# A change to a kernel

A Trainium2 kernel in raw Bass. Each change is traced through the code before it is run; then its result is given, and at the end why.

## The inputs

From the reference program:

~~~python
kernel_name = 'mk_gnn_preln_d2_gnn_r8_f19c20'
~~~

The reference program's inputs, by name, type and shape:

~~~text
x: float32 [6250, 128]
src: int32 [206250]
dst: int32 [206250]
edge_attr_64: float32 [206250, 64]
L0_gnn_W1: float32 [128, 128]
L0_gnn_b1: float32 [128]
L0_gnn_W2: float32 [128, 128]
L0_gnn_b2: float32 [128]
L1_gnn_u: float32 [64, 64]
L1_gnn_w1: float32 [256, 256]
L1_gnn_b1: float32 [256]
L1_gnn_w2: float32 [256, 256]
L1_gnn_b2: float32 [256]
L1_gnn_w3: float32 [256, 128]
L1_gnn_b3: float32 [128]
~~~

## The kernel

This version passes the check below. Parts that the changes do not touch are left out, as marked.

~~~python
import itertools
from contextlib import ExitStack
import concourse.bass as bass
from concourse import mybir
ALU = mybir.AluOpType
ACT = mybir.ActivationFunctionType
AX = mybir.AxisListType
F32 = mybir.dt.float32
F16 = mybir.dt.float16
I32 = mybir.dt.int32
I16 = mybir.dt.int16
P = 128
N, F = 6250, 128
E = 206250
HI = -(-N // P)
NP = HI * P
# ... lines 17 to 29 left out
NB = NG // BG
BN = BG * GN
# ... lines 32 to 51 left out
EF = 64
HOT = AQ * AC * AW + EF - AW
# ... lines 54 to 67 left out
AROUNDS = -(-NP // AW)
assert OVER % AC == 0 and 0 < OVER < AE and TURNS * AQ * AU == AT and AU % AS == 0
def build(nc, x, src, dst, attr, W1, b1, W2, b2, u, w1, c1, w2, c2, w3, c3, out):
    with ExitStack() as top:
        def sb(name, shape, dt, ctx=top):
            return ctx.enter_context(nc.sbuf_tensor(name, shape, dt))
        def ps(name, shape, ctx):
            return ctx.enter_context(nc.psum_tensor(name, shape, F32))
        def sem(name, ctx=top):
            return ctx.enter_context(nc.semaphore(name))
        def scratch(name, shape, dt):
            return nc.dram_tensor(name, shape, dt, kind="Internal").ap()
# ... lines 80 to 86 stand in the diff
        pstart = sb("pstart", [TP, FETCHES], F32)
        pcode = sb("pcode", [TP, FETCHES], F32)
# ... lines 89 to 95 left out
        W1_sb = sb("W1_sb", [P, F], F32)
        agg = sb("agg", [2 * EF, NP + AW], F32)
# ... lines 98 to 123 left out
        def inverse_root(ch, y, root, d, t):
            ch.link(nc.vector.reciprocal(y, root))
            ch.link(nc.vector.tensor_tensor(t, y, y, ALU.mult))
            ch.link(nc.vector.tensor_tensor(t, t, d, ALU.mult))
# ... lines 128 to 149 left out
        TB = 4
        BATCH = [(k, min(TB, HI - k)) for k in range(0, HI, TB)]
# ... lines 152 to 163 left out
        g_all = sb("g_all", [P, HI, 2, F], F16)
        g_hi, g_lo = g_all[:, :, 0, :], g_all[:, :, 1, :]
        operand_ctx = top.enter_context(ExitStack())
        scaled = sb("scaled", [P, 2, GB, F], F32, operand_ctx)
        gap = sb("gap", [P, 6 * F], F32, operand_ctx)
        h = sb("h", [P, HI, F], F32, operand_ctx)
        with ExitStack() as ph:
# ... lines 171 to 192 left out
            most_i = sb("most_i", [1, 1], I32, ph)
            rnd = sb("rnd", [1, 1], F32, ph)
# ... lines 195 to 202 stand in the diff
            hi_n = sb("hi_n", [TP, FETCHES, PN], I32, ph)
            turn_n = sb("turn_n", [TP, FETCHES, PN], F32, ph)
# ... lines 205 to 207 left out
            arows = sb("arows", [P, AU, AQ, AC, EF], F32, ph)
# ... lines 209 to 215 left out
            tp = ps("tp1", [P, 2, 512], ph)
            agg_p = ps("agg_p", [P, AS, 512], ph)
            heads_p = agg_p[:, :, :].rearrange("p b n -> p (b n)")
# ... lines 219 to 230 stand in the diff
            s_const = sem("s_const", ph)
            s_codes = sem("s_codes", ph)
# ... lines 233 to 257 left out
            s_shift = sem("s_shift", ph)
            s_w = sem("s_w1", ph)
# ... lines 260 to 271 left out
            s_norm_p = sem("s_norm_p", ph)
            s_norm = sem("s_norm", ph)
# ... lines 274 to 288 left out
            def _(sp):
# ... lines 290 to 338 left out
                sp.wait_ge(s_w, 32)
            @block.gpsimd
            def _(pool):
# ... lines 342 to 381 left out
                nc.gpsimd.tensor_scalar(sdis[:, :], dis[:, :], SC1, 0.0, ALU.mult, ALU.add).then_inc(s_sdis, 1)
# ... lines 383 to 401 left out
            def _(dve):
# ... lines 403 to 411 left out
                def add_unit(r, i, k):
# ... lines 413 to 416 left out
                    for q in range(AQ):
                        dve.wait_ge(s_moved, n * AQ + (q + AS * AQ))
                        nc.vector.tensor_tensor(agg[:, bass.ds(at[q], AW)], agg[:, bass.ds(at[q], AW)],
                                                agg_p[:, k % AS, q * EF:q * EF + AW], ALU.add).then_inc(s_moved, 1)
# ... lines 421 to 425 left out
                nc.vector.tensor_scalar(ident[:, :], rel[:, :], 0.0, None, ALU.is_equal).then_inc(s_iota, 1)
# ... lines 427 to 435 left out
                nc.vector.tensor_scalar(tgt[:, :], tgt[:, :], -0.5, None, ALU.add).then_inc(s_heads_b, 1)
# ... lines 437 to 451 left out
                for n in range(UNITS_A):
# ... lines 453 to 463 left out
                    elif m == 7:
# ... lines 465 to 468 left out
                        nc.vector.tensor_scalar(var[:, :], mean_var[:, :, 1], EPS, None, ALU.add).then_inc(s_var, 1)
                    elif m == 19:
                        dve.wait_ge(s_root, 1)
                        inverse_root(ch, rstd[:, :], root[:, :], var[:, :], tmp[:, :])
                        nc.vector.scalar_tensor_tensor(out=shift[:, :], in0=mean_var[:, :, 0], scalar=-1.0,
                                                       in1=rstd[:, :], op0=ALU.mult, op1=ALU.mult).then_inc(s_shift, 1)
# ... lines 475 to 482 left out
                    elif m == 8:
                        dve.wait_ge(s_w, 32)
                        nc.vector.tensor_tensor(square[:, :], W1_sb[:, :], W1_sb[:, :], ALU.mult).then_inc(s_square, 1)
# ... lines 486 to 501 left out
                    elif m == 20:
                        dve.wait_ge(s_recounted, HI)
                        ch.link(nc.vector.tensor_scalar(cnt2[:, :], sign2[:, :], 0.5, SR / 2.0, ALU.mult, ALU.add))
                        nc.vector.scalar_tensor_tensor(out=cnt[:, 0:HI], in0=cnt[:, 0:HI], scalar=float(SR),
                                                       in1=cnt2[:, :], op0=ALU.mult, op1=ALU.add).then_inc(s_first, 1)
                    elif m == 22:
# ... lines 508 to 511 left out
                        nc.vector.tensor_scalar(deg[:, :], deg[:, :], 1.0, 1.0, ALU.add, ALU.max).then_inc(s_var, 1)
# ... lines 513 to 537 left out
                    elif m == 21:
                        dve.wait_ge(s_norm, 1)
# ... lines 540 to 552 left out
                with dve.If(rounds > 1):
                    with dve.Fori(1, rounds) as r:
                        nc.vector.tensor_scalar(iota_w[:, :], iota_w[:, :], float(AW), None, ALU.add).then_inc(s_turn, 1)
                        nc.vector.tensor_scalar(base_i[:, :], base_i[:, :], AW, NP, ALU.add, ALU.min).then_inc(s_turn, 1)
# ... lines 557 to 566 left out
            def _(act):
# ... lines 568 to 593 left out
                act.dma_start(W1_sb[:, :], W1).then_inc(s_w, 16)
                with nc.allow_non_contiguous_dma(reason="a bias, one element per partition"):
                    act.dma_start(b1_sb[:, :], b1.rearrange("(p a) -> p a", a=1)).then_inc(s_w, 16)
                for f, (t, c, n) in enumerate(AFILL):
                    act.wait_ge(s_aturned, f + 1)
                    nc.scalar.copy(relT[:, t:AT:2, c:c + n].rearrange("p q c -> p c q"),
# ... lines 600 to 609 left out
                nc.scalar.activation(root[:, :], var[:, :], ACT.Sqrt).then_inc(s_root, 1)
                act.wait_ge(s_norm_p, 1)
                nc.scalar.activation(norm[:, :], norm_p[:, :], ACT.Sqrt).then_inc(s_norm, 1)
                act.wait_ge(s_shift, 1)
                for i, (k, n) in enumerate(BATCH):
                    for c in range(k, k + n):
# ... lines 616 to 626 stand in the diff
                    if i == 2:
                        act.wait_ge(s_pads, 2)
# ... lines 629 to 636 left out
                def scale(q):
# ... lines 638 to 640 left out
                    for c in range(n):
                        ins = nc.scalar.activation(scaled[:, q % 2, c, :], h[:, k + c, :], ACT.Identity,
                                                   scale=sdis[:, k + c:k + c + 1])
                    ins.then_inc(s_scaled, 1)
                    act.wait_ge(s_scaled, q + 1)
                    nc.scalar.copy(g_hi[:, k:k + n, :], scaled[:, q % 2, 0:n, :]).then_inc(s_hi, 1)
                act.wait_ge(s_stored, 48)
                act.wait_ge(s_sdis, 1)
# ... lines 649 to 655 stand in the diff
                def sum_unit(r, i, k):
                    n = (r * TURNS + i) * AU + k
# ... lines 658 to 660 left out
                    for q in range(AQ):
                        for c in range(AC):
                            e = (q * AC + c) * AW
                            t = c % 2 * EF
                            ins = nc.tensor.matmul(agg_p[t:t + EF, k % AS, q * EF:(q + 1) * EF], arows[:, k, q, c, :],
                                                   hot[:, k % AS, e:e + EF], start=(c < 2), stop=(c >= AC - 2))
                    ins.then_inc(s_summed, 1)
                pe.wait_ge(s_iota, 3)
                for f, (t, c, n) in enumerate(AFILL):
# ... lines 670 to 672 left out
                    for k in range(n):
                        ins = nc.tensor.transpose(tp[:, f % 2, k * AH:(k + 1) * AH],
                                                  arel[:, t, :].rearrange("q (p c) -> q c p", c=AC)[:, c + k, :],
                                                  ident[0:AH, 0:AH])
                    ins.then_inc(s_aturned, 1)
                for t in range(2):
                    nc.tensor.transpose(last_p[:, t * AH:(t + 1) * AH], arel[:, t, AE - 1:AE], ident[0:AH, 0:AH]
# ... lines 680 to 686 left out
                for n in range(UNITS_A):
                    sum_unit(0, n // AU, n % AU)
                    m = n - 2 * AU
                    if m == 9:
                        pe.wait_ge(s_square, 2)
                        nc.tensor.matmul(norm_p[:, :], square[:, :], ones_p[:, :], start=True, stop=True
# ... lines 693 to 698 stand in the diff
                        nc.tensor.matmul(next_p[:, :], corner[:, :], cnt[:, 1:HI + 1], start=False, stop=True
                                         ).then_inc(s_small_p, 2)
                        nc.tensor.transpose(firstT_p[:, :], cnt[:, 0:HI], ident[:, :]).then_inc(s_small_p, 1)
                    elif m == 23:
                        pe.wait_ge(s_next, 1)
                        nc.tensor.transpose(nextT_p[:, :], next_sb[:, :], ident[:, :]).then_inc(s_small_p, 1)
                    elif m == 25:
                        pe.wait_ge(s_dis, 1)
                        pe.wait_ge(s_mxT, 1)
                        nc.tensor.transpose(disT_p[:, :], dis[:, :], ident[:, :]).then_inc(s_small_p, 1)
                        nc.tensor.transpose(mx_p[:, :], mxT[:, :], ident[0:HI, 0:HI]).then_inc(s_small_p, 1)
                    elif m == 28:
                        pe.wait_ge(s_startT, 16)
                        pe.wait_ge(s_disT, 1)
                        nc.tensor.transpose(start_p[:, :], startT[:, 0:TP * PN:PN], ident[0:FETCHES, 0:FETCHES]
# ... lines 714 to 722 left out
        GP, GN4 = BN // 4, 4
        TURN = [NB - 2, NB - 1] + list(range(NB - 2))
# ... lines 725 to 727 left out
        M1, M2 = w1.shape[1] // P, w2.shape[1] // P
        assert M1 == M2 and DONE[NB] == HI
        KU = F + EF
        HALVES = [(range(i, i + GN4 // 2), slice(i * GP, (i + GN4 // 2) * GP)) for i in range(0, GN4, GN4 // 2)]
# ... lines 732 to 737 left out
        total = sb("total", [P, NP], F32)
        g2 = total[:, :].bitcast(F16).rearrange("p (c s f) -> p c s f", s=2, f=F)
        total2 = g_all[:, :, :, :].rearrange("p c s f -> p (c s f)").bitcast(F32)
        h0 = ql_1[:, :, :, :, :].rearrange("p h k s t -> p h (k s t)").rearrange("p h (c f) -> p h c f", f=F)
        uv = sb("uv", [P, 2, 4, F], F32)
# ... lines 743 to 746 left out
        z1 = sb("z1", [P, M1, BN], F32)
        a1 = sb("a1", [P, M1, BN], F32)
        z2 = sb("z2", [P, M2, BN], F32)
        a2 = sb("a2", [P, M2, BN], F32)
        hT = sb("hT2", [P, BN], F32)
        yT = sb("yT", [P, BN], F32)
# ... lines 753 to 765 stand in the diff
        u_sb = sb("u_sb", [EF, 1], F32)
        c1_sb = sb("c1_sb", [P, M1], F32)
# ... lines 768 to 775 stand in the diff
        with ExitStack() as ph:
            loops_set = sem("loops_set", ph)
            win_p = ps("win_p", [P, 4, 512], ph)
            dense_p = ps("dense_p", [P, 2, 512], ph)
            code_p = ps("code_p", [P, 2, 2, TP], ph)
            lin_p = ps("lin_p", [P, 4, F], ph)
# ... lines 782 to 784 left out
            y_p = win_p[0:GP, 0, 0:GN4 * F].rearrange("p (k f) -> p k f", f=F)
            half_p = [code_p[:, 0, :, :].rearrange("p k w -> p (k w)"), dense_p[:, 0, 0:BN // 2]]
            ylast_p = [lin_p[0:GP, 0:GN4 // 2, :],
                       dense_p[0:GP, 1, 0:GN4 // 2 * F].rearrange("p (k f) -> p k f", f=F)]
            s_w = sem("s_w2", ph)
# ... lines 790 to 793 left out
            s_c1 = sem("s_c1", ph)
            s_pad = sem("s_pad2", ph)
            turned = sem("turned", ph)
# ... lines 797 to 809 left out
            small_ready = [sem(f"small_ready{h}", ph) for h in range(2)]
            stored = [sem(f"stored{h}", ph) for h in range(2)]
            xh_ready = sem("xh_ready", ph)
            across_ready = [sem(f"across_ready{h}", ph) for h in range(2)]
            joined = sem("joined", ph)
            h_halved = sem("h_halved", ph)
# ... lines 816 to 835 left out
            s_chain = sem("s_chain", ph)
            s_stage = sem("s_stage", ph)
# ... lines 838 to 844 stand in the diff
                eng.sem_inc(s_stage, 1)
                eng.wait_ge(s_stage, 5 * n)
            class Rounds:
                def __init__(self, layer):
                    self.layer = layer
                    self.turned = sem(f"turned_r{layer}", ph)
# ... lines 851 to 863 left out
                def gpsimd(self, pool, rounds):
                    def fetch(r, i, h):
                        gate(pool, self.turned, r * NB + i * 2 + (h + 1))
# ... lines 867 to 869 left out
                    def next_round(r):
                        nc.gpsimd.tensor_scalar(start_1[:, :], start_1[:, :], float(P), float(E), ALU.add, ALU.min
# ... lines 872 to 958 left out
                def tensor(self, pe, rounds, g):
                    def turn_codes(r, b, h):
# ... lines 961 to 965 left out
                        ins.then_inc(self.turned, 1)
# ... lines 967 to 997 left out
                    pe.sem_inc(self.turned, 2)
# ... lines 999 to 1017 left out
            def _(sp):
                def load_weights():
                    sp.dma_start(W_sb[:, :], W2).then_inc(s_w, 16)
                    sp.dma_start(w1a[:, :], w1[0:F, :]).then_inc(s_w, 16)
                    for t in range(2):
                        sp.dma_start(w1b[t * EF:(t + 1) * EF, :], w1[F:KU, :]).then_inc(s_w, 16)
                    sp.dma_start(w1u[:, :], w1[KU:KU + EF, :]).then_inc(s_w, 16)
# ... lines 1025 to 1030 stand in the diff
                        sp.dma_start(b2_row[:, :], b2.rearrange("(a n) -> a n", a=1).to_broadcast([P, F])
                                     ).then_inc(s_w, 16)
                        sp.dma_start(c3_sb[:, :], c3.rearrange("(p a) -> p a", a=1)).then_inc(s_vec, 16)
                        sp.dma_start(c2_sb[:, :], c2.rearrange("(m p) -> p m", p=P)).then_inc(s_vec, 16)
                def load_x(e):
                    b, h = TURN[e], e % 2
                    n = (min((b + 1) * BN, N) - b * BN) // GP
                    sp.dma_start(xt[0:GP, h, 0:n, :],
                                 x[b * BN:b * BN + n * GP, :].rearrange("(k p) f -> p k f", p=GP)
                                 ).then_inc(small_ready[h], 16)
                    if n < GN4:
# ... lines 1042 to 1051 stand in the diff
                        sp.wait_ge(joined, e - 1)
                    else:
                        sp.wait_ge(lo_ready, NB)
                    for t in range(2):
                        sp.dma_start(across[t * EF:(t + 1) * EF, h, :],
                                     agg[(1 - t) * EF:(2 - t) * EF, b * BN:(b + 1) * BN]
                                     ).then_inc(across_ready[h], 16)
                def small_loads(e):
# ... lines 1060 to 1068 stand in the diff
                        next_stage(sp, n)
                    load_weights()
                    for e in range(NB):
                        load_across(e)
                        small_loads(e)
                with sp.Else():
                    load_x(0)
                    load_x(1)
# ... lines 1077 to 1085 stand in the diff
                    load_across(1)
                    for e in range(2, NB):
                        sp.wait_ge(dense2_done, e - 1)
                        sp.wait_ge(saved[TURN[e] % 2], 16 * (TURN[e] // 2 + 1))
                        sp.dma_start(adj[:, e % 2, :, :], adj_d[:, :, TURN[e] * BN:(TURN[e] + 1) * BN]
                                     ).then_inc(adj_ready[e % 2], 16)
                        small_loads(e)
                        load_across(e)
                sp.wait_ge(s_vec, 16 * 2)
# ... lines 1095 to 1105 stand in the diff
                    b, h = TURN[e], e % 2
                    n = (min((b + 1) * BN, N) - b * BN) // GP
                    if e == NB - 1:
                        for i, (ks, cols) in enumerate(HALVES):
                            pool.wait_ge(y_added, e + i + 1)
                            pool.dma_start(out[b * BN + cols.start:b * BN + cols.stop, :]
                                           .rearrange("(k p) f -> p k f", p=GP),
                                           xt[0:GP, h, ks[0]:ks[-1] + 1, :]).then_inc(stored[h], 16)
                        return
                    pool.wait_ge(y_added, e + 1)
                    pool.dma_start(out[b * BN:b * BN + n * GP, :].rearrange("(k p) f -> p k f", p=GP),
                                   xt[0:GP, h, 0:n, :]).then_inc(stored[h], 16)
                    if n < GN4:
                        pool.dma_start(out[b * BN + n * GP:N, :], xt[0:N - b * BN - n * GP, h, n, :]
# ... lines 1120 to 1139 left out
                with pool.Else():
# ... lines 1141 to 1144 left out
                    for b in range(2, NB):
                        pool.wait_ge(turned, b - 1)
# ... lines 1147 to 1159 left out
                            pcode[:, b * 2:b * 2 + 2].unsqueeze(2).to_broadcast([TP, 2, P - PN]), ALU.subtract
                        ).then_inc(relative1, 1)
# ... lines 1162 to 1167 stand in the diff
                def vectors():
                    nc.vector.tensor_scalar(scale_own[:, :], dis[:, :], inv[:, 0:1], None, ALU.mult).then_inc(s_ident, 1)
                    nc.vector.tensor_scalar(scale_next[:, :], dis[:, :], scale2[:, 0:1], None, ALU.mult
                                            ).then_inc(s_ident, 1)
                def small_vectors():
                    dve.wait_ge(s_small, 1)
                    dve.wait_ge(s_w, 16 * W_LOADS)
# ... lines 1175 to 1180 stand in the diff
                    dve.wait_ge(lin1_done, t + 1)
                    dve.wait_ge(s_ident, VECTORS)
# ... lines 1183 to 1185 left out
                    for k in range(DONE[t + 1] - c):
                        ins = nc.vector.scalar_tensor_tensor(
                            out=uv[:, t % 2, k, :], in0=lin_p[:, k, :], scalar=scale_own[:, c + k:c + k + 1],
                            in1=b1_row[:, :], op0=ALU.mult, op1=ALU.add)
# ... lines 1190 to 1195 left out
                def join(e):
                    b, h = TURN[e], e % 2
                    dve.wait_ge(across_ready[h], 32 * (e // 2 + 1))
                    nc.vector.tensor_tensor(agg[:, b * BN:(b + 1) * BN], agg[:, b * BN:(b + 1) * BN],
                                            across[:, h, :], ALU.add).then_inc(joined, 1)
                def finish_halves(e, h):
# ... lines 1202 to 1204 left out
                    for z, a, z_ready, a_ready in ((z1, a1, z1_ready, a1_ready), (z2, a2, z2_ready, a2_ready)):
                        for i, (ks, cols) in enumerate(HALVES):
                            for q in range(M1):
                                dve.wait_ge(z_ready, (e + i) * M1 + (q + 1))
                                nc.vector.scalar_tensor_tensor(out=a[:, q, cols], in0=z[:, q, cols], scalar=SLOPE,
                                                               in1=z[:, q, cols], op0=ALU.mult, op1=ALU.max
                                                               ).then_inc(a_ready, 1)
                    for i, (ks, cols) in enumerate(HALVES):
                        dve.wait_ge(y_done, e + i + 1)
                        of = slice(ks[0], ks[-1] + 1)
                        nc.vector.tensor_tensor(xt[0:GP, h, of, :], xt[0:GP, h, of, :], ylast_p[i], ALU.add
                                                ).then_inc(y_added, 1)
                def finish(e):
                    b, h = TURN[e], e % 2
                    step = [0]
                    def link(ins):
                        step[0] += 1
# ... lines 1222 to 1228 stand in the diff
                        ins = nc.vector.scalar_tensor_tensor(
                            out=hl[0:GP, k, :], in0=lin_p[0:GP, k, :], scalar=scale_out[0:GP, b * 4 + k:b * 4 + k + 1],
                            in1=b2_row[0:GP, :], op0=ALU.mult, op1=ALU.add).then_inc(t_ready, 1)
                    dve.wait_ge(t_ready, (e + 1) * GN4)
                    dve.wait_ge(xh_ready, e + 1)
                    link(nc.vector.scalar_tensor_tensor(out=xt[0:GP, h, :, :], in0=hl[0:GP, :, :], scalar=0.0,
                                                        in1=xt[0:GP, h, :, :], op0=ALU.max, op1=ALU.add))
                    for k in range(GN4):
                        step[0] += 1
                        nc.vector.bn_stats(stats[0:GP, k, :], xt[0:GP, h, k, :]).then_inc(s_chain, 1)
                    dve.wait_ge(s_chain, e * CHAIN + step[0])
                    for k in range(GN4):
# ... lines 1241 to 1243 left out
                    nc.vector.tensor_scalar(var[0:GP, :], mean_var[0:GP, :, 1], EPS, None, ALU.add
                                            ).then_inc(var_ready, 1)
                    dve.wait_ge(root_ready, e + 1)
                    link(nc.vector.reciprocal(rstd[0:GP, :], root[0:GP, :]))
                    link(nc.vector.tensor_tensor(tmp[0:GP, :], rstd[0:GP, :], rstd[0:GP, :], ALU.mult))
                    link(nc.vector.tensor_tensor(tmp[0:GP, :], tmp[0:GP, :], var[0:GP, :], ALU.mult))
                    link(nc.vector.tensor_scalar(tmp[0:GP, :], tmp[0:GP, :], -0.5, 1.5, ALU.mult, ALU.add))
                    link(nc.vector.tensor_tensor(rstd[0:GP, :], rstd[0:GP, :], tmp[0:GP, :], ALU.mult))
                    nc.vector.scalar_tensor_tensor(out=shift[0:GP, :], in0=mean_var[0:GP, :, 0], scalar=-1.0,
                                                   in1=rstd[0:GP, :], op0=ALU.mult, op1=ALU.mult
# ... lines 1254 to 1259 left out
                    for z, a, z_ready, a_ready in ((z1, a1, z1_ready, a1_ready), (z2, a2, z2_ready, a2_ready)):
                        for q in range(M1):
                            dve.wait_ge(z_ready, e * M1 + (q + 1))
                            nc.vector.scalar_tensor_tensor(out=a[:, q, :], in0=z[:, q, :], scalar=SLOPE,
                                                           in1=z[:, q, :], op0=ALU.mult, op1=ALU.max
# ... lines 1265 to 1268 left out
                    nc.vector.tensor_tensor(xt[0:GP, h, :, :], xt[0:GP, h, :, :], y_p[:, :, :], ALU.add
                                            ).then_inc(y_added, 1)
                nc.vector.memset(xt[:, 1, GN4 - 1, :], 0.0).then_inc(s_pad, 1)
                nc.vector.tensor_copy(ident16[:, :], ident[:, :]).then_inc(s_ident, 1)
# ... lines 1273 to 1322 left out
            def _(act):
                def take_codes(b):
                    act.wait_ge(turned, b + 1)
# ... lines 1326 to 1331 left out
                def take_block(b):
                    act.wait_ge(dense_done, b + 1)
                    nc.scalar.copy(total[:, b * BN:(b + 1) * BN], dense_p[:, b % 2, 0:BN]).then_inc(taken, 1)
                def high(t):
# ... lines 1336 to 1343 left out
                    nc.scalar.copy(g2[:, c:c + n, 0, :], uv[:, t % 2, 0:n, :]).then_inc(hi_ready, 1)
                def keep_own(sums, n):
                    for i, (k, m) in enumerate(BATCH):
                        act.wait_ge(own_done, n * len(BATCH) + i + 1)
                        nc.scalar.copy(sums[:, k * P:(k + m) * P], dense_p[:, i % 2, 0:m * P]).then_inc(own_kept, 1)
                def take(e):
# ... lines 1350 to 1352 left out
                    nc.scalar.copy(tot[:, e % 2, :], dense_p[:, e % 2, 0:BN]).then_inc(tot_ready, 1)
                def finish_halves(e, h):
# ... lines 1355 to 1359 left out
                    for z, bias, zp_done, z_ready in ((z1, c1_sb, z1p_done, z1_ready),
                                                      (z2, c2_sb, z2p_done, z2_ready)):
                        for i, (ks, cols) in enumerate(HALVES):
                            for q in range(M1):
                                act.wait_ge(zp_done, (e + i) * M1 + (q + 1))
                                nc.scalar.activation(z[:, q, cols], win_p[:, i * M1 + q, 0:BN // 2], ACT.Identity,
# ... lines 1366 to 1370 left out
                def finish(e):
                    h = e % 2
                    act.wait_ge(var_ready, e + 1)
                    nc.scalar.activation(root[0:GP, :], var[0:GP, :], ACT.Sqrt).then_inc(root_ready, 1)
# ... lines 1375 to 1378 left out
                    for k in range(GN4):
                        ins = nc.scalar.activation(hl[0:GP, k, :], xt[0:GP, h, k, :], ACT.Relu,
                                                   bias=shift[0:GP, k:k + 1], scale=rstd[0:GP, k:k + 1])
                    ins.then_inc(hl_ready, 1)
                    for z, bias, zp_done, z_ready in ((z1, c1_sb, z1p_done, z1_ready),
                                                      (z2, c2_sb, z2p_done, z2_ready)):
                        for q in range(M1):
                            act.wait_ge(zp_done, e * M1 + (q + 1))
# ... lines 1387 to 1391 left out
                with act.If(rounds > 1):
# ... lines 1393 to 1399 left out
                    keep_own(total2, 1)
                    next_stage(act, 4)
# ... lines 1402 to 1408 stand in the diff
                    take_codes(0)
                    for b in range(NB):
# ... lines 1411 to 1414 left out
                        for j in range(BG):
                            for k in range(GW):
                                n = b * WINDOWS + j * GW + k
                                act.wait_ge(built, n + 1)
                                nc.scalar.copy(adj[:, b % 2, :, j * GN + k * WN:j * GN + (k + 1) * WN],
# ... lines 1420 to 1424 left out
                                high(b - 2)
                    for t in (NB - 2, NB - 1):
# ... lines 1427 to 1433 stand in the diff
            @block.tensor
            def _(pe):
                def turn_codes(b):
# ... lines 1437 to 1439 left out
                    for k in range(2):
                        for t in range(2):
                            ins = nc.tensor.transpose(code_p[:, t, k, :], ql_1[:, b % 2, k, :, t], ident[0:TP, 0:TP])
                    ins.then_inc(turned, 1)
# ... lines 1444 to 1468 left out
                def first_linear(t):
# ... lines 1470 to 1472 left out
                    for k in range(DONE[t + 1] - c):
                        ins = nc.tensor.matmul(lin_p[:, k, :], total[:, (c + k) * P:(c + k + 1) * P], W1_sb[:, :],
                                               start=True, stop=True)
                    ins.then_inc(lin1_done, 1)
                def small_products():
                    pe.wait_ge(s_w, 16 * W_LOADS)
# ... lines 1479 to 1485 stand in the diff
                        if n * len(BATCH) + i >= 2:
                            pe.wait_ge(own_kept, n * len(BATCH) + i - 1)
# ... lines 1488 to 1491 left out
                        ins.then_inc(own_done, 1)
                def stages(e, sums):
# ... lines 1494 to 1500 stand in the diff
                            pe.wait_ge(tot_ready, e + 1)
                        for k in range(GN4):
                            of = (tot[:, h, k * GP:(k + 1) * GP] if sums is None
                                  else sums[:, b * BN + k * GP:b * BN + (k + 1) * GP])
                            ins = nc.tensor.matmul(lin_p[0:GP, k, :], of, W_sb[:, :], start=True, stop=True)
                        ins.then_inc(lin_done, 1)
                    def attributes():
# ... lines 1508 to 1510 left out
                        for q in range(M1):
                            rows = slice(q * EF, (q + 1) * EF)
                            nc.tensor.matmul(zz_p[:, q, :], w1b[rows, q * P:(q + 1) * P],
                                             agg[rows, b * BN:(b + 1) * BN], start=True, stop=False)
                    def turn_back():
# ... lines 1516 to 1518 left out
                        for k in range(GN4):
                            ins = nc.tensor.transpose(turn_p[:, k * GP:(k + 1) * GP], hl[0:GP, k, :],
                                                      ident[0:GP, 0:GP])
                        ins.then_inc(turn_done, 1)
                    def mlp1():
                        pe.wait_ge(hT_ready, e + 1)
                        for q in range(M1):
                            nc.tensor.matmul(zz_p[:, q, :], w1a[:, q * P:(q + 1) * P], hT[:, :],
                                             start=False, stop=True).then_inc(z1p_done, 1)
                    def mlp2():
                        for k in range(M1):
                            pe.wait_ge(a1_ready, e * M1 + (k + 1))
                            for q in range(M2):
                                if k == 0 and q > 0:
                                    pe.wait_ge(z1_ready, e * M1 + (q + 1))
                                ins = nc.tensor.matmul(zz_p[:, q, :], w2_sb[:, k, q * P:(q + 1) * P],
                                                       a1[:, k, :], start=(k == 0), stop=(k == M1 - 1))
                                if k == M1 - 1:
                                    ins.then_inc(z2p_done, 1)
                    def mlp3():
                        for k in range(M2):
                            pe.wait_ge(a2_ready, e * M2 + (k + 1))
                            ins = nc.tensor.matmul(yT_p[:, :], w3_sb[:, k, :], a2[:, k, :],
# ... lines 1542 to 1549 left out
                def last_stages(sums):
# ... lines 1551 to 1572 left out
                    for i, (ks, cols) in enumerate(HALVES):
                        for k in range(M1):
                            pe.wait_ge(a1_ready, (e + i) * M1 + (k + 1))
                            for q in range(M2):
                                if k == 0 and q > 0:
                                    pe.wait_ge(z1_ready, (e + i) * M1 + (q + 1))
# ... lines 1579 to 1583 left out
                    for i, (ks, cols) in enumerate(HALVES):
                        for k in range(M2):
                            pe.wait_ge(a2_ready, (e + i) * M2 + (k + 1))
# ... lines 1587 to 1675 left out
~~~

## The check

Each version is built for the chip and then run in the instruction-level simulator with its race detector on. The run must end, and the outputs must be finite and agree with the reference within bounds. A version can fail by a data race, a semaphore race, a deadlock, NaN or inf, wrong values, a read of memory that it has not written, or a refusal by the build. The simulator fills memory that was never written with NaN and refuses most reads of bytes that still belong to an earlier tile.

## Change 1, to the kernel above

~~~diff
--- before.py
+++ after.py
@@ -80,7 +80,7 @@
         ql_d = scratch("ql_d", (EP, 2), F32)
         first_d = scratch("first_d", (NP,), F32)
         dis_d = scratch("dis_d", (NP,), F32)
-        h_d = scratch("h_d", (NP, F), F32)
+        rs_d = scratch("rs_d", (2 * NP,), F32)
         adj_d = scratch("adj_d", (P, HI, NP), F16)
         ident = sb("ident", [P, P], F32)
         dis = sb("dis", [P, HI], F32)
@@ -195,8 +195,11 @@
             cap = sb("cap", [1, AROUNDS], F32, ph)
             stats = sb("stats1", [P, HI, 6], F32, ph)
             mean_var = sb("mean_var1", [P, HI, 2], F32, ph)
-            var, root, tmp, rstd, shift, deg, droot, dtmp, sdis = (sb(f"{n}_x", [P, HI], F32, ph) for n in (
-                "var", "root", "tmp", "rstd", "shift", "deg", "droot", "dtmp", "sdis"))
+            var, root, tmp, deg, droot, dtmp, sdis = (sb(f"{n}_x", [P, HI], F32, ph) for n in (
+                "var", "root", "tmp", "deg", "droot", "dtmp", "sdis"))
+            rs = sb("rs", [P, 2, HI], F32, ph)
+            rstd, shift = rs[:, 0, :], rs[:, 1, :]
+            rsT = sb("rsT", [2 * HI, P], F32, ph)
             square = sb("square", [P, F], F32, ph)
             ones = sb("ones", [1, P], F32, ph)
             node_i = sb("node_i", [TP, FETCHES, PN], I32, ph)
@@ -219,12 +222,16 @@
             small_p = ps("small_p", [P, 2, 512], ph)
             next_p = small_p[:, 0, 0:HI]
             mx_p = small_p[0:1, 0, 64:64 + HI]
-            norm_p = ps("norm_p", [P, 1], ph)
+            rank_p = ps("rank_p", [P, 512], ph)
+            norm_p = rank_p[:, 0:1]
+            rsT_p = rank_p[0:2 * HI, 3 * P:4 * P]
             last_p = small_p[0:1, 0, 256:256 + AT]
             firstT_p, nextT_p, disT_p = (small_p[0:HI, 1, k * P:(k + 1) * P] for k in range(3))
             start_p = small_p[0:TP, 1, 3 * P:3 * P + FETCHES]
             s_h = sem("s_h1", ph)
-            s_h_d = sem("s_h_d", ph)
+            s_rsT_p = sem("s_rsT_p", ph)
+            s_rsT = sem("s_rsT", ph)
+            s_rs_d = sem("s_rs_d", ph)
             s_edges = sem("s_edges", ph)
             s_iota = sem("s_iota", ph)
             s_targets = sem("s_targets", ph)
@@ -616,11 +623,11 @@
                         ins = nc.scalar.activation(h[:, c, :], h[:, c, :], ACT.Relu, bias=shift[:, c:c + 1],
                                                    scale=rstd[:, c:c + 1])
                     ins.then_inc(s_h, 1)
-                    if i % 4 == 0:
-                        c = max(k - 3 * TB, 0)
-                        act.wait_ge(s_h, i + 1)
-                        act.dma_start(h_d[c * P:(k + n) * P, :].rearrange("(c p) f -> p c f", p=P), h[:, c:k + n, :]
-                                      ).then_inc(s_h_d, 16)
+                    if i == 7:
+                        act.wait_ge(s_rsT_p, 1)
+                        nc.scalar.copy(rsT[:, :], rsT_p[:, :]).then_inc(s_rsT, 1)
+                        act.wait_ge(s_rsT, 1)
+                        act.dma_start(rs_d.rearrange("(r p) -> r p", p=P), rsT[:, :]).then_inc(s_rs_d, 16)
                     if i == 4:
                         act.wait_ge(s_var, 2)
                         nc.scalar.activation(droot[:, :], deg[:, :], ACT.Sqrt).then_inc(s_root, 1)
@@ -649,7 +656,8 @@
                 for q in range(len(SPLIT)):
                     scale(q)
                 hold_rounds(act, "act", s_most)
-                act.wait_ge(s_h_d, 16 * -(-len(BATCH) // 4))
+                act.wait_ge(s_h, len(BATCH))
+                act.wait_ge(s_rs_d, 16)
             @block.tensor
             def _(pe):
                 pe.sem_inc(s_summed, AU)
@@ -693,6 +701,10 @@
                                          ).then_inc(s_norm_p, 1)
                     elif m == 10:
                         rounds = attr_rounds(pe)
+                    elif m == 22:
+                        pe.wait_ge(s_shift, 1)
+                        nc.tensor.transpose(rsT_p[:, :], rs[:, :, :].rearrange("p t c -> p (t c)"), ident[:, :]
+                                            ).then_inc(s_rsT_p, 1)
                     elif m == 21:
                         pe.wait_ge(s_first, 1)
                         nc.tensor.matmul(next_p[:, :], below[:, :], cnt[:, 0:HI], start=True, stop=False)
@@ -753,13 +765,13 @@
         hl = sb("hl", [P, GN4, F], F32)
         xt = sb("xt", [P, 2, GN4, F], F32)
         late = adj_all[:, 2 * HI * BN:2 * HI * BN + 2 * GU * UP * MV].bitcast(F32)
-        used = itertools.accumulate((2 * BN, F, M1 * P, M1 * P, M1 * P, M1 * M2 * P, M2 * F, F, GP, NB * 4), initial=0)
+        used = itertools.accumulate((2 * BN, F, M1 * P, M1 * P, M1 * P, M1 * M2 * P, M2 * F, F, GP, GP, NB * 4), initial=0)
         cuts = list(used)
         assert cuts[-1] <= GU * UP * MV
-        tot, W_sb, w1a, w1b, w1u, w2_sb, w3_sb, b2_row, dis_g, scale_out = (
+        tot, W_sb, w1a, w1b, w1u, w2_sb, w3_sb, b2_row, dis_g, rs_g, scale_out = (
             late[:, a:b] for a, b in zip(cuts, cuts[1:]))
         tot = tot.rearrange("p (h n) -> p h n", h=2)
-        w1u, dis_g = w1u[0:EF, :], dis_g[0:NB * 4, :]
+        w1u, dis_g, rs_g = w1u[0:EF, :], dis_g[0:NB * 4, :], rs_g[0:2 * NB * 4, :]
         w2_sb = w2_sb.rearrange("p (m n) -> p m n", m=M1)
         w3_sb = w3_sb.rearrange("p (m n) -> p m n", m=M2)
         b1_row = sb("b1_row", [P, F], F32)
@@ -768,8 +780,8 @@
         c2_sb = sb("c2_sb", [P, M2], F32)
         c3_sb = sb("c3_sb", [P, 1], F32)
         ident16 = sb("ident16", [P, P], F16)
-        scale_own = sb("scale_own", [P, HI], F32)
-        scale_next = sb("scale_next", [P, HI], F32)
+        rs_half = sb("rs_half", [P, 2, NB * 4], F32)
+        scale_own, scale_next = rs_half[:, 0, 0:HI], rs_half[:, 1, 0:HI]
         stats = sb("stats", [P, GN4, 6], F32)
         mean_var = sb("mean_var", [P, GN4, 2], F32)
         var, root, rstd, tmp, shift = (sb(f"{n}_l", [P, GN4], F32) for n in ("var", "root", "rstd", "tmp", "shift"))
@@ -838,7 +850,7 @@
             own_done = sem("own_done", ph)
             own_kept = sem("own_kept", ph)
             CHAIN = 16 + 3 * GN4
-            W_LOADS = 11
+            W_LOADS = 12
             VECTORS = 3
             def next_stage(eng, n):
                 eng.drain()
@@ -1025,6 +1037,7 @@
                     sp.dma_start(w2_sb[:, :, :], w2.rearrange("(m p) n -> p m n", p=P)).then_inc(s_w, 16)
                     sp.dma_start(w3_sb[:, :, :], w3.rearrange("(m p) n -> p m n", p=P)).then_inc(s_w, 16)
                     sp.dma_start(dis_g[:, :], dis_d.rearrange("(g p) -> g p", p=GP)).then_inc(s_w, 16)
+                    sp.dma_start(rs_g[:, :], rs_d.rearrange("(r p) -> r p", p=GP)).then_inc(s_w, 16)
                     with nc.allow_non_contiguous_dma(reason="vectors, one element per partition"):
                         sp.dma_start(u_sb[:, :], u[0:1, :].rearrange("a n -> n a")).then_inc(s_w, 16)
                         sp.dma_start(c1_sb[:, :], c1.rearrange("(m p) -> p m", p=P)).then_inc(s_w, 16)
@@ -1042,10 +1055,6 @@
                         sp.wait_ge(s_pad, 1)
                         sp.dma_start(xt[0:N - b * BN - n * GP, h, n, :], x[b * BN + n * GP:N, :]
                                      ).then_inc(small_ready[h], 16)
-                def load_h(e):
-                    b, h = TURN[e], e % 2
-                    sp.dma_start(h0[:, h, :, :], h_d[b * BN:(b + 1) * BN, :].rearrange("(k p) f -> p k f", p=GP)
-                                 ).then_inc(small_ready[h], 16)
                 def load_across(e):
                     b, h = TURN[e], e % 2
                     if e >= 2:
@@ -1060,9 +1069,7 @@
                     h = e % 2
                     if e >= 2:
                         sp.wait_ge(stored[h], 16 * (e // 2) + (16 if h else 0))
-                        sp.wait_ge(xh_ready, e - 1)
                     load_x(e)
-                    load_h(e)
                 sp.dma_start(b1_row[:, :], b1.rearrange("(a n) -> a n", a=1).to_broadcast([P, F])).then_inc(s_row, 16)
                 with sp.If(held["sp"] > 1):
                     for n in range(1, 6):
@@ -1077,9 +1084,6 @@
                     for b in range(NB - 2):
                         sp.wait_ge(evicted, (b + 1) * WINDOWS)
                         sp.dma_start(adj_d[:, :, b * BN:(b + 1) * BN], adj[:, b % 2, :, :]).then_inc(saved[b % 2], 16)
-                    for h in range(2):
-                        sp.wait_ge(turned, NB - 1 + h)
-                        load_h(h)
                     sp.wait_ge(built, NB * WINDOWS)
                     load_weights()
                     load_across(0)
@@ -1095,11 +1099,17 @@
             @block.gpsimd
             def _(pool):
                 def add_half(e):
-                    h = e % 2
-                    pool.wait_ge(small_ready[h], 32 * (e // 2 + 1) + (16 if h else 0))
-                    nc.gpsimd.tensor_scalar(out=h0[:, h, :, :], in0=h0[:, h, :, :], scalar1=0.5, scalar2=0.0,
-                                            op0=ALU.mult, op1=ALU.add).then_inc(h_halved, 1)
-                    pool.wait_ge(h_halved, e + 1)
+                    b, h = TURN[e], e % 2
+                    pool.wait_ge(s_c1, 4)
+                    pool.wait_ge(small_ready[h], 16 * (e // 2 + 1) + (16 if h else 0))
+                    for k in range(GN4):
+                        g = b * GN4 + k
+                        nc.gpsimd.tensor_scalar(h0[:, h, k, :], xt[0:GP, h, k, :], rs_half[0:GP, 0, g:g + 1],
+                                                rs_half[0:GP, 1, g:g + 1], ALU.mult, ALU.add).then_inc(h_halved, 1)
+                    pool.wait_ge(h_halved, e * (GN4 + 1) + GN4)
+                    nc.gpsimd.tensor_scalar(out=h0[:, h, :, :], in0=h0[:, h, :, :], scalar1=0.0, scalar2=0.0,
+                                            op0=ALU.max, op1=ALU.add).then_inc(h_halved, 1)
+                    pool.wait_ge(h_halved, (e + 1) * (GN4 + 1))
                     nc.gpsimd.tensor_tensor(out=xt[0:GP, h, :, :], in0=xt[0:GP, h, :, :], in1=h0[:, h, :, :], op=ALU.add
                                             ).then_inc(xh_ready, 1)
                 def store(e):
@@ -1162,6 +1172,7 @@
                         pool.wait_ge(relative1, b * 2 + 1)
                         nc.gpsimd.tensor_scalar(ql_1[:, h, :, 0:P - PN, 0], ql_1[:, h, :, 0:P - PN, 0], float(CLIP), None, ALU.min
                                                 ).then_inc(relative1, 1)
+                    pool.wait_ge(turned, NB)
                     outputs()
             @block.vector
             def _(dve):
@@ -1175,6 +1186,8 @@
                     nc.vector.tensor_tensor(c1_sb[:, :], c1_sb[:, :], lin_p[:, 0, 0:M1], ALU.add).then_inc(s_c1, 1)
                     nc.vector.tensor_scalar(scale_out[0:GP, :], lin_p[0:GP, 1, 0:NB * 4], inv2[0:GP, 0:1], 0.5,
                                             ALU.mult, ALU.mult).then_inc(s_c1, 1)
+                    nc.vector.tensor_scalar(rs_half[0:GP, :, :].rearrange("p t g -> p (t g)"),
+                                            lin_p[0:GP, 2, 0:2 * NB * 4], 0.5, None, ALU.mult).then_inc(s_c1, 1)
                     nc.vector.tensor_scalar(b2_row[:, :], b2_row[:, :], 0.5, None, ALU.mult).then_inc(s_c1, 1)
                 def add_bias(t):
                     c = DONE[t]
@@ -1222,7 +1235,7 @@
                         ins.then_inc(s_chain, 1)
                         dve.wait_ge(s_chain, e * CHAIN + step[0])
                     dve.wait_ge(lin_done, e + 1)
-                    dve.wait_ge(s_c1, 3)
+                    dve.wait_ge(s_c1, 4)
                     if e >= 1:
                         dve.wait_ge(turn_done, e)
                     for k in range(GN4):
@@ -1402,7 +1415,7 @@
                     general[1].scalar(act, rounds)
                     next_stage(act, 5)
                     act.wait_ge(s_vec, 16 * 2)
-                    act.wait_ge(s_c1, 3)
+                    act.wait_ge(s_c1, 4)
                     for e in range(NB):
                         finish(e)
                 with act.Else():
@@ -1427,7 +1440,7 @@
                         take_block(t)
                         high(t)
                     act.wait_ge(s_vec, 16 * 2)
-                    act.wait_ge(s_c1, 3)
+                    act.wait_ge(s_c1, 4)
                     for e in range(NB):
                         take(e)
                         finish(e)
@@ -1479,7 +1492,8 @@
                     for q in range(M1):
                         nc.tensor.matmul(lin_p[:, 0, q:q + 1], w1u[:, q * P:(q + 1) * P], u_sb[:, :],
                                          start=True, stop=True)
-                    nc.tensor.transpose(lin_p[0:GP, 1, 0:NB * 4], dis_g[:, :], ident[0:NB * 4, 0:NB * 4]
+                    nc.tensor.transpose(lin_p[0:GP, 1, 0:NB * 4], dis_g[:, :], ident[0:NB * 4, 0:NB * 4])
+                    nc.tensor.transpose(lin_p[0:GP, 2, 0:2 * NB * 4], rs_g[:, :], ident[0:2 * NB * 4, 0:2 * NB * 4]
                                         ).then_inc(s_small, 1)
                 def sum_own(g, n):
                     for i, (k, m) in enumerate(BATCH):
@@ -1494,7 +1508,7 @@
                     b, h = TURN[e], e % 2
                     def linear():
                         if e == 0:
-                            pe.wait_ge(s_c1, 3)
+                            pe.wait_ge(s_c1, 4)
                         else:
                             pe.wait_ge(t_ready, e * GN4)
                         if sums is None:
~~~

### Trace

1. Hunks in order.
- Scratch: `h_d` goes, `rs_d` of 2·NP floats comes.
- Phase 1 SBUF: `rstd` and `shift` become halves of `rs`; `rsT` [2·HI, P] is new.
- Phase 1 PSUM: `rank_p`, one bank, holds `norm_p` (column 0) and `rsT_p` (columns 384–511). Semaphores `s_rsT_p`, `s_rsT`, `s_rs_d` replace `s_h_d`.
- ACT: the `h_d` stores with their `s_h` waits go; at `i == 7` a copy and one store come; tail waits change.
- PE: a transpose at `m == 22`.
- Phase 2 SBUF: `rs_g` is cut from `late`; `rs_half` holds `scale_own` and `scale_next`. `W_LOADS` becomes 12.
- SP: one load added; `load_h` and its `turned` and `xh_ready` waits go.
- Pool: `add_half` recomputes h/2; `turned` wait before `outputs()`.
- DVE: a fourth `s_c1` step; every printed wait of 3 becomes 4. PE `small_products` gains a transpose.

2. Shapes. HI = 49, NP = 6272. `ident[0:NB * 4, ...]`, GP = BN/4 and HI columns inside NB·4 fit BN = 448, GP = 112, NB = 14 (14·448 = 6272). Then 2·NB·4 = 112 partitions for `rs_g`, and the transpose gives `lin_p[0:112, 2, 0:112]`, inside F = 128. The `rs` transpose is [128, 98] to [98, 128], and `rank_p` has 98 rows there. All fp32; legal on PE.

3. Addresses. `rsT` row t·49+c, column p goes to `rs_d[t·6272 + c·128 + p]`, the node index. Read back with p = 112, row t·56+g holds nodes 112g to 112g+111. After the transpose, `rs_half[p, t, g]` is half the value of node 112g+p. Pool uses g = b·4+k, matching `xt` row `b * BN + k * GP + p`. relu(x·rstd/2 + shift/2) = h/2, as the old halving gave, up to rounding.

4. Does the PE read finished `rs`? The `ch.link` chain completes `rstd`, then `shift` carries `s_shift`; the PE has `pe.wait_ge(s_shift, 1)`. Closed for both halves.

5. PSUM bank `rank_p`: can the transpose overlap ACT's read of `norm_p`? The Trainium skill's PSUM page says two engines in one bank and quadrant collide whatever the columns. ACT increments `s_root` before reading `norm_p`, so `s_shift` alone does not order it. DVE at `m == 21` has `dve.wait_ge(s_norm, 1)`, and the transpose follows `sum_unit(0, n)` with m = 22. Whether that unit waits on DVE work issued after DVE's own m = 21 sits in lines 658–660 and 453–463, left out. In time the norm product is issued 13 units earlier. This place stays open, with the position 22-after-21 consistent with an order through `hot`.

6. ACT at `i == 7` waits for PE m = 22. Deadlock? ACT already stops at `i == 4` on `s_var` 2, which DVE gives at m = 22, and PE m = 21 needs `s_first` from DVE m = 20. No printed PE wait before m = 22 needs ACT after `i == 7`. The copy has its own wait before the store: `act.wait_ge(s_rsT, 1)`. The store is a single DMA; `act.wait_ge(s_rs_d, 16)` meets it inside the phase.

7. Removed `s_h` waits. Formerly the i = 12 wait ordered every write of `h` before `scale` reads it. Now `act.wait_ge(s_h, len(BATCH))` stands after all scales. Is the read of `h` in `scale(0)` unordered? `s_rsT` at i = 7 follows batches 0–7 on the same strictly FIFO engine, so chunks 0–31 are covered. `scale(0)` has `act.wait_ge(s_scaled, q + 1)` after its activations, and these follow all thirteen batches, so `scale(1)` onwards is covered. Only a `SPLIT[0]` reaching past chunk 31 would be exposed; its definition is left out.

8. `late` and space. 112 more columns are guarded by `assert cuts[-1] <= GU * UP * MV`, whose factors are left out. `rsT` adds 512 bytes per partition in phase 1; the total cannot be formed. PSUM: tp 2 banks, `small_p` 2, AS for `agg_p`, and `norm_p` already needed something beyond them; with whole banks the count is unchanged.

9. `small_products` and `s_c1`. The `s_small` increment moves to the last transpose, and PE completes in order, so both are in. DVE increments `s_c1` four times: c1, `scale_out`, `rs_half`, `b2_row`. PE `linear` waits 4 before reusing `lin_p`. W_LOADS 11+1 = 12 with the one new load.

10. Alias: `rs_half` overwrites `scale_own` and `scale_next`. `scale_own` is read by DVE in `add_bias`, ahead on the same engine; `small_products` reuses the same `lin_p`. The reader of `scale_next` is not printed (probably `add_bias` or ACT's `high`). If ACT reads it, its last read needs an order before `small_vectors`; the call site of that function is left out too. Open, not a finding.

11. Pool counts. e = 0: `small_ready[0]` 16, one load. e = 1: b = 13, n = (6250−5824)//112 = 3, a second load of 90 rows, wait 16+16 = 32. e = 3: 48. Last, e = 13: 16·7+16 = 128, equal to eight loads. `h_halved`: at e = 0 waits 4, then 5; at e = 1, 9 then 10. The pad rows of `xt` come from DVE's memset through `s_pad`, so they are finite.

12. `h0` lies on `ql_1`. The removed SP waits on `turned` protected PE's reads; `pool.wait_ge(turned, NB)` replaces them, and `turn_codes` increments once per block. Slot reuse at e+2: both writer and reader are Pool now, and `small_ready` at e+2 follows `stored[h]`, which follows `xh_ready`. So the dropped `xh_ready` wait in SP guarded only `h0`.

13. Operand legality: Pool's `tensor_scalar` takes two fp32 [P, 1] SBUF scalars and no PSUM. Does `s_c1` at 4 ever depend on `add_half`? It needs `s_small` and weights, loaded by SP after `built`; nothing printed there needs `xh_ready`.

14. Weighing. No printed line gives a certain fault. The riskiest access is the shared `rank_p` bank at m = 22, then the overwrite of `scale_next`; neither can be followed to a failure. Pool's new reads of `rs_half` are closed by `pool.wait_ge(s_c1, 4)` and its writes of `h0` over `ql_1` by `pool.wait_ge(turned, NB)`, the ACT reads of `h` from `scale(1)` onwards by `act.wait_ge(s_scaled, q + 1)`. The forecast is a pass; were it to fail, a data race would be the likeliest form.

Verdict before the run: it passes the check (chance of passing: 70 in 100).

### Result

The version failed with a data race.

~~~text
PsumBankConflict: PSUM bank conflict (core 0): PE WRITE(rank_p) and the earlier Activation READ(rank_p) both use PSUM bank 7, partitions 0-31, and nothing orders them: the earlier instruction is Activation instruction #123 and engine PE is only synchronized with Activation instructions through #122.
Prior Instruction I-4241 : ACT Activation wait:S[s_norm_p]>=1 out=[dt.float32@norm_set:[[1, 128], [1, 1]]] in=[dt.float32@rank_p_set:[[512, 128], [1, 1]], 0, 1, 0] func=ActivationFunctionType.Sqrt  update:S[s_norm]++1
Current Instruction I-5708 :  PE Matmult wait:S[s_shift]>=1 out=[dt.float32@rank_p_set+384:[[512, 98], [1, 128]]] in=[dt.float32@ident_set:[[128, 128], [1, 128]], dt.float32@rs_set:[[98, 128], [1, 98]]] start_tensor_calc=True stop_tensor_calc=True is_transpose=True tile_size=(128, 128) tile_position=(0, 0)  update:S[s_rsT_p]++1
~~~

## Trying a fix

Step 5 named this pair and left it open. The PE write is the `rsT_p` transpose, waiting only on `s_shift`; Activation #123 is the Sqrt of `norm_p`, beyond the covered #122. `s_norm` counts that read's completion; waiting on it before the transpose orders bank 7 and keeps the shared tile.

~~~diff
--- before.py
+++ after.py
@@ -703,4 +703,5 @@
                         rounds = attr_rounds(pe)
                     elif m == 22:
+                        pe.wait_ge(s_norm, 1)
                         pe.wait_ge(s_shift, 1)
                         nc.tensor.transpose(rsT_p[:, :], rs[:, :, :].rearrange("p t c -> p (t c)"), ident[:, :]
~~~

The norm activation increments `s_norm` on completion, so the transpose can no longer overlap its read. That activation needs only the PE product of m = 9 and stands ahead of ACT's wait at `i == 7`, so no cycle appears, and the semaphore gets a single increment. The remaining risk is a second fault hidden by this one, in the reuse of `scale_next`, the bound of `SPLIT[0]`, or the phase 2 counts. A pass is more likely than not. Chance of passing: 83 in 100.

The patched version passed the check.

The run confirms that the one added wait closes the conflict and that nothing else fails in the simulator; the patched version was not run on a chip. The patch cures the fault and keeps the whole change. It gives up only the freedom of the PE to reach the transpose before ACT has read `norm_p`. The norm activation does not need the PE product alone, as the try has it: in ACT's stream it also stands behind the Sqrt of `var`, and the run shows that this closes no cycle. Mending it through DVE, with a wait on `s_norm` ahead of its `s_shift` increment, would also order the pair (not run).

## Why change 1 failed

The rule that decides the case comes from the Trainium skill's PSUM page and the message: two engines must be ordered per bank and quadrant, whatever the columns. In the kernel before, `norm_p` had its own PSUM tensor, and no later write to it is printed.

The PSUM page makes an actual overlap a hardware error with wrong reads. Nothing forbids that overlap on a chip (not run).

The trace in hindsight. Step 5 went wrong. It found the shared bank, the rule, and that "`s_shift` alone does not order it", then excused the place: "with the position 22-after-21 consistent with an order through `hot`". DVE's `m == 21` and PE's `m == 22` are positions in two engines' separate instruction streams and number no common order. The latest link from ACT to this transpose in the printed lines goes through `s_root`, and ACT's code puts the `norm_p` read after that increment. No printed PE wait before the transpose names `s_norm`, so the printed lines showed no order for this pair, and a failure by a data race should have led the forecast. The waits of `sum_unit` are left out, so only the run settles that they give no order either.

Step 14 ranks this access riskiest and rightly calls no fault certain from the printed lines, but its forecast of a pass rests on the order that step 5 only supposed. Step 8 was right that the bank count need not grow; bank 7 fits that.

The overwrite of `scale_next` that step 10 left open is present in the patched version too, which ran clean in the simulator.

To carry over. When a change packs a new PSUM result into a bank and quadrant that another engine has read earlier, find an order from the completion of that read to the new write. A wait on the semaphore that the read raises gives one, and so does a chain through another engine that waited for it or through a semaphore raised by a later compute instruction of the same in-order engine; a semaphore raised by an earlier instruction of the reading engine does not cover it.
